# Expert feed-forward: new column order for the gathered token rows, and evenly split hidden halves in the narrow branch, in both layers

A Trainium2 kernel in raw Bass, reviewed for correctness before it was run.

## The reference

~~~python
import numpy as np
import jax
import jax.numpy as jnp
def _softmax(x, axis=-1):
    return jax.nn.softmax(x, axis=axis)
def _gelu(x):
    return jax.nn.gelu(x, approximate=True)
def _silu(x):
    return jax.nn.silu(x)
def _sigmoid(x):
    return jax.nn.sigmoid(x)
def _layernorm(x, axis=-1, eps=1e-05):
    m = jnp.mean(x, axis=axis, keepdims=True)
    v = jnp.var(x, axis=axis, keepdims=True)
    return (x - m) / jnp.sqrt(v + eps)
def _scatter_add(tgt, idx, src, axis=0):
    return tgt.at[idx].add(src)
def _segment_sum(src, seg, n):
    return jax.ops.segment_sum(src, seg, n)
kernel_name = 'mk_xattn_ffn_d2_seqx_r4_8e1316'
def setup_inputs(seed: int=0):
    np.random.seed(seed)
    _w = jnp.asarray
    def _rec_inputs():
        import jax
        import jax.numpy as jnp
        _rk = jax.random.key(seed)
        x = 7.22e-05 + 1 * jax.random.normal(jax.random.fold_in(_rk, 1), (16, 112, 256), jnp.float32)
        _lenS = 112 - jax.random.randint(jax.random.fold_in(_rk, 7), (16,), 0, max(1, 112 // 4) + 1, jnp.int32)
        _lenS2 = 375 - jax.random.randint(jax.random.fold_in(_rk, 8), (16,), 0, max(1, 375 // 4) + 1, jnp.int32)
        _ctx_1024P = jax.random.normal(jax.random.fold_in(_rk, 11), (16, 16, 256), jnp.float32)
        _ctx_1024c = jax.random.dirichlet(jax.random.fold_in(_rk, 511), 0.3 * jnp.ones((16,), jnp.float32), (16, 375))
        _ctx_1024t = jnp.einsum('bsk,bkd->bsd', _ctx_1024c, _ctx_1024P)
        _ctx_1024t = _ctx_1024t * jax.lax.rsqrt(jnp.mean(jnp.square(_ctx_1024t)) + 1e-12) * 0.953939
        ctx_1024 = 4.13588e-05 + 0.999923 * (_ctx_1024t + 0.3 * jax.random.normal(jax.random.fold_in(_rk, 611), (16, 375, 256), jnp.float32))
        _validS = jnp.arange(112)[None, :] < _lenS[:, None]
        _validS2 = jnp.arange(375)[None, :] < _lenS2[:, None]
        _causal = jnp.tril(jnp.ones((112, 112), dtype=bool))
        mask_1x1xSxS2_ff0 = jnp.where(jnp.ones((1, 1, 112, 375), dtype=bool), 0.0, -1000000000.0).astype(jnp.float32)
        mask_BxS_bk1 = jnp.broadcast_to(_validS[:, :], (16, 112))
        return (x, ctx_1024, mask_1x1xSxS2_ff0, mask_BxS_bk1)
    x, ctx_1024, mask_1x1xSxS2_ff0, mask_BxS_bk1 = _rec_inputs()
    def _L0_xattn_setup():
        import jax, jax.numpy as jnp
        import numpy as np
        import math
        B, S, D, H = (4, 512, 256, 16)
        HD = D // H
        key = jax.random.key(seed)
        ks = jax.random.split(key, 7)
        scale = 1.0 / math.sqrt(D)
        return {'q': jax.random.normal(ks[0], (B, S, D), jnp.float32), 'k': jax.random.normal(ks[1], (B, S, D), jnp.float32), 'v': jax.random.normal(ks[2], (B, S, D), jnp.float32), 'mask': jnp.zeros((1, 1, S, S), jnp.float32), 'wq': jax.random.normal(ks[3], (D, D), jnp.float32) * scale, 'wk': jax.random.normal(ks[4], (D, D), jnp.float32) * scale, 'wv': jax.random.normal(ks[5], (D, D), jnp.float32) * scale, 'wo': jax.random.normal(ks[6], (D, D), jnp.float32) * scale}
    _L0_xattn_all = _L0_xattn_setup()
    _L0_xattn_in = {k: v for k, v in _L0_xattn_all.items() if k in ('wq', 'wk', 'wv', 'wo')}
    del _L0_xattn_all
    def _L0_ffn_setup():
        import jax, jax.numpy as jnp
        import numpy as np
        TOP_K = 2
        CAP_FACTOR = 1.25
        def _gelu(x):
            return 0.5 * x * (1.0 + jnp.tanh(jnp.sqrt(2.0 / jnp.pi) * (x + 0.044715 * x ** 3)))
        key = jax.random.key(seed)
        ks = jax.random.split(key, 6)
        B, S, D, F, E = (4, 512, 256, 1024, 8)
        return {'hidden_states': jax.random.normal(ks[0], (B, S, D), dtype=jnp.float32), 'wr': jax.random.normal(ks[1], (E, D), dtype=jnp.float32) * 0.02, 'w1': jax.random.normal(ks[2], (E, D, F), dtype=jnp.float32) * 0.02, 'b1': jnp.zeros((E, F), dtype=jnp.float32), 'w2': jax.random.normal(ks[3], (E, F, D), dtype=jnp.float32) * 0.02, 'b2': jnp.zeros((E, D), dtype=jnp.float32)}
    _L0_ffn_all = _L0_ffn_setup()
    _L0_ffn_in = {k: v for k, v in _L0_ffn_all.items() if k in ('wr', 'w1', 'b1', 'w2', 'b2')}
    del _L0_ffn_all
    def _L1_xattn_setup():
        import jax, jax.numpy as jnp
        import numpy as np
        B, S, D = (16, 512, 256)
        NEG_BIG = 1000000000.0
        key0 = jax.random.key(seed)
        kq, kk, kv, km = jax.random.split(key0, 4)
        query = jax.random.normal(kq, (B, S, D), dtype=jnp.float32)
        key = jax.random.normal(kk, (B, S, D), dtype=jnp.float32)
        value = jax.random.normal(kv, (B, S, D), dtype=jnp.float32)
        mask = jax.random.randint(km, (B, S), 0, 2).astype(jnp.bool_)
        return {'query': query, 'key': key, 'value': value, 'mask': mask}
    _L1_xattn_all = _L1_xattn_setup()
    _L1_xattn_in = {k: v for k, v in _L1_xattn_all.items() if k in ()}
    del _L1_xattn_all
    def _L1_ffn_setup():
        import jax, jax.numpy as jnp
        import numpy as np
        E = 8
        JITTER = 0.01
        def _sparse_mixer_routing(logits):
            top_vals, top_idx = jax.lax.top_k(logits, 2)
            eidx = jnp.arange(logits.shape[-1])
            def _multiplier(thr, base_logits, idx):
                factor = jnp.maximum(jnp.abs(logits), thr)
                mask = (thr - logits) / factor > 2.0 * JITTER
                probs = jax.nn.softmax(jnp.where(mask, -jnp.inf, base_logits), axis=-1)
                return jnp.take_along_axis(probs, idx, axis=-1)
            mult1 = _multiplier(top_vals[:, :1], logits, top_idx[:, :1])
            scat = jnp.where(eidx[None, :] == top_idx[:, :1], -jnp.inf, logits)
            mult2 = _multiplier(top_vals[:, 1:2], scat, top_idx[:, 1:2])
            return (jnp.concatenate([mult1, mult2], axis=-1), top_idx)
        key = jax.random.key(seed)
        ks = jax.random.split(key, 5)
        H, F = (256, 1024)
        scale = 0.02
        return {'hidden_states': jax.random.normal(ks[0], (1, 512, H), jnp.float32), 'gate_w': jax.random.normal(ks[1], (H, E), jnp.float32) * scale, 'w1': jax.random.normal(ks[2], (E, H, F), jnp.float32) * scale, 'w2': jax.random.normal(ks[3], (E, F, H), jnp.float32) * scale, 'w3': jax.random.normal(ks[4], (E, H, F), jnp.float32) * scale}
    _L1_ffn_all = _L1_ffn_setup()
    _L1_ffn_in = {k: v for k, v in _L1_ffn_all.items() if k in ('gate_w', 'w1', 'w2', 'w3')}
    del _L1_ffn_all
    return {'x': x, 'ctx_1024': ctx_1024, 'mask_1x1xSxS2_ff0': mask_1x1xSxS2_ff0, 'mask_BxS_bk1': mask_BxS_bk1, 'L0_xattn_wq': _L0_xattn_in['wq'], 'L0_xattn_wk': _L0_xattn_in['wk'], 'L0_xattn_wv': _L0_xattn_in['wv'], 'L0_xattn_wo': _L0_xattn_in['wo'], 'L0_ffn_wr': _L0_ffn_in['wr'], 'L0_ffn_w1': _L0_ffn_in['w1'], 'L0_ffn_b1': _L0_ffn_in['b1'], 'L0_ffn_w2': _L0_ffn_in['w2'], 'L0_ffn_b2': _L0_ffn_in['b2'], 'L1_ffn_gate_w': _L1_ffn_in['gate_w'], 'L1_ffn_w1': _L1_ffn_in['w1'], 'L1_ffn_w2': _L1_ffn_in['w2'], 'L1_ffn_w3': _L1_ffn_in['w3']}
def reference(x, ctx_1024, mask_1x1xSxS2_ff0, mask_BxS_bk1, L0_xattn_wq, L0_xattn_wk, L0_xattn_wv, L0_xattn_wo, L0_ffn_wr, L0_ffn_w1, L0_ffn_b1, L0_ffn_w2, L0_ffn_b2, L1_ffn_gate_w, L1_ffn_w1, L1_ffn_w2, L1_ffn_w3):
    import jax
    import jax.numpy as jnp
    def _L0_xattn_ref(q, k, v, mask, wq, wk, wv, wo):
        import jax, jax.numpy as jnp
        import numpy as np
        import math
        B, S, D, H = (4, 512, 256, 16)
        HD = D // H
        bsz, seqlen, _ = q.shape
        xq = (q @ wq).reshape(bsz, seqlen, H, HD).transpose(0, 2, 1, 3)
        xk = (k @ wk).reshape(bsz, k.shape[1], H, HD).transpose(0, 2, 1, 3)
        xv = (v @ wv).reshape(bsz, v.shape[1], H, HD).transpose(0, 2, 1, 3)
        scores = jnp.einsum('bhqd,bhkd->bhqk', xq, xk) / math.sqrt(HD)
        scores = scores + mask
        attn = jax.nn.softmax(scores.astype(jnp.float32), axis=-1)
        out = jnp.einsum('bhqk,bhkd->bhqd', attn, xv)
        out = out.transpose(0, 2, 1, 3).reshape(bsz, seqlen, -1)
        return out @ wo
    def _L0_ffn_ref(hidden_states, wr, w1, b1, w2, b2):
        import jax, jax.numpy as jnp
        import numpy as np
        TOP_K = 2
        CAP_FACTOR = 1.25
        def _gelu(x):
            return 0.5 * x * (1.0 + jnp.tanh(jnp.sqrt(2.0 / jnp.pi) * (x + 0.044715 * x ** 3)))
        B, S, D = hidden_states.shape
        E = wr.shape[0]
        x = hidden_states.reshape(-1, D)
        T = x.shape[0]
        logits = x @ wr.T
        vals, idx = jax.lax.top_k(logits, TOP_K)
        sparse = jnp.full((T, E), -jnp.inf, dtype=logits.dtype)
        sparse = sparse.at[jnp.arange(T)[:, None], idx].set(vals)
        gating = jax.nn.softmax(sparse, axis=-1)
        cap = max(8, int(max(1, T * TOP_K // E) * CAP_FACTOR))
        mask = (idx[:, :, None] == jnp.arange(E)).any(axis=1)
        pos = jnp.cumsum(mask.astype(jnp.int32), axis=0) - 1
        keep = mask & (pos < cap)
        slot = jnp.where(keep, pos, cap)
        e_grid = jnp.broadcast_to(jnp.arange(E)[None, :], (T, E))
        t_grid = jnp.broadcast_to(jnp.arange(T)[:, None], (T, E))
        dispatch = jnp.full((E, cap + 1), T, dtype=jnp.int32)
        dispatch = dispatch.at[e_grid, slot].set(t_grid)[:, :cap]
        x_pad = jnp.concatenate([x, jnp.zeros((1, D), x.dtype)], axis=0)
        g_pad = jnp.concatenate([gating, jnp.zeros((1, E), gating.dtype)], axis=0)
        xg = x_pad[dispatch]
        h = _gelu(jnp.einsum('ecd,edf->ecf', xg, w1) + b1[:, None, :])
        y = jnp.einsum('ecf,efd->ecd', h, w2) + b2[:, None, :]
        g = g_pad[dispatch, jnp.arange(E)[:, None]]
        wy = y * g[..., None]
        out = jax.ops.segment_sum(wy.reshape(-1, D), dispatch.reshape(-1), num_segments=T + 1)[:T]
        return out.reshape(B, S, D)
    def _L1_xattn_ref(query, key, value, mask):
        import jax, jax.numpy as jnp
        import numpy as np
        B, S, D = (16, 512, 256)
        NEG_BIG = 1000000000.0
        d = query.shape[-1]
        scale = 1.0 / jnp.sqrt(jnp.asarray(d, dtype=query.dtype))
        e = jnp.einsum('bid,bjd->bij', query, key) * scale
        m = mask.astype(query.dtype)[:, :, None]
        e = e - (1.0 - m) * NEG_BIG
        a = jax.nn.softmax(e, axis=-1)
        return jnp.einsum('bij,bjd->bid', a, value)
    def _L1_ffn_ref(hidden_states, gate_w, w1, w2, w3):
        import jax, jax.numpy as jnp
        import numpy as np
        E = 8
        JITTER = 0.01
        def _sparse_mixer_routing(logits):
            top_vals, top_idx = jax.lax.top_k(logits, 2)
            eidx = jnp.arange(logits.shape[-1])
            def _multiplier(thr, base_logits, idx):
                factor = jnp.maximum(jnp.abs(logits), thr)
                mask = (thr - logits) / factor > 2.0 * JITTER
                probs = jax.nn.softmax(jnp.where(mask, -jnp.inf, base_logits), axis=-1)
                return jnp.take_along_axis(probs, idx, axis=-1)
            mult1 = _multiplier(top_vals[:, :1], logits, top_idx[:, :1])
            scat = jnp.where(eidx[None, :] == top_idx[:, :1], -jnp.inf, logits)
            mult2 = _multiplier(top_vals[:, 1:2], scat, top_idx[:, 1:2])
            return (jnp.concatenate([mult1, mult2], axis=-1), top_idx)
        B, S, H = hidden_states.shape
        x = hidden_states.reshape(-1, H)
        logits = x @ gate_w
        mult, sel = _sparse_mixer_routing(logits)
        w = jnp.sum(mult[:, :, None] * (sel[:, :, None] == jnp.arange(E)[None, None, :]), axis=1)
        h = jax.nn.silu(jnp.einsum('th,ehf->etf', x, w1)) * jnp.einsum('th,ehf->etf', x, w3)
        out = jnp.einsum('etf,efh,te->th', h, w2, w)
        return out.reshape(B, S, H)
    x = x + _L0_xattn_ref(_layernorm(x, axis=-1), ctx_1024, ctx_1024, mask_1x1xSxS2_ff0, L0_xattn_wq, L0_xattn_wk, L0_xattn_wv, L0_xattn_wo)
    x = x + _L0_ffn_ref(_layernorm(x, axis=-1), L0_ffn_wr, L0_ffn_w1, L0_ffn_b1, L0_ffn_w2, L0_ffn_b2)
    x = x + _L1_xattn_ref(_layernorm(x, axis=-1), ctx_1024, ctx_1024, mask_BxS_bk1)
    x = x + _L1_ffn_ref(_layernorm(x, axis=-1), L1_ffn_gate_w, L1_ffn_w1, L1_ffn_w2, L1_ffn_w3)
    return x
_drawn_inputs = setup_inputs
def setup_inputs(seed=0):
    import zlib
    import numpy as np
    out = dict(_drawn_inputs(seed))
    spreads = {'L0_ffn_b1': (0.0, 0.361), 'L0_ffn_b2': (0.0, 0.1)}
    factors = {}
    for name, (base, spread) in spreads.items():
        noise = np.random.default_rng([zlib.crc32(name.encode()), seed]).standard_normal(out[name].shape)
        drawn = base * np.exp(spread * noise) if base else spread * noise
        out[name] = jnp.asarray(drawn.astype(out[name].dtype))
    for name, factor in factors.items():
        out[name] = (out[name] * factor).astype(out[name].dtype)
    return out
~~~

## The kernel before

This version passed the check below.

Parts that the change does not touch are left out, as marked.

~~~python
from contextlib import ExitStack
import concourse.bass as bass
from concourse import mybir
F32 = mybir.dt.float32
F32R = mybir.dt.float32r
I32 = mybir.dt.int32
U8 = mybir.dt.uint8
ALU = mybir.AluOpType
ACT = mybir.ActivationFunctionType
AX = mybir.AxisListType
B, S, D, KEYS = 16, 112, 256, 375
H, HD = 16, 16
E, F = 8, 1024
T = B * S
N = B * H
CAP = 560
NARROW = 448
HALF = 280
ROWS = E * CAP
DUMP = ROWS
CAPX = T
ROWS2 = E * CAPX
RW, RW_ID = 268, 264
KC = 125
KP = 376
NEG_BIG = 1.0e9
EPS = 1e-5
C_ID, C_TRI, C_ONE, C_RANK, C_CAP, C_CAP2, C_I, C_J, C_P, C_N = \
    0, 128, 240, 368, 376, 384, 392, 402, 422, 424
NI, NJ = 10, 20
NR, NR0, NSTG = 10, 1, 4
NCHUNK = 80
XLOADS = ((0, 2), (2, 4), (4, 8), (8, B))
KTERMS, QTERMS = (0, 1, 0), (0, 0, 1)
K_LANDED, Q_LANDED = 16 * 3, 16 * 2 * 3
ROWS_KQ = 96
NPT = 8
NY = 4
# ... lines 39 to 49 left out
def build_kernel(nc, x, ctx_n, ctx_t, mask, bmask, wq, wk, wv, wo, wrt, w1, b1, w2, b2, gw, v1, v2, v3, const, out):
    top = ExitStack()
    with top:
        def sb(name, shape, dt=F32, at=top):
            return at.enter_context(nc.sbuf_tensor(name, shape, dt))
        def sem(name):
            return top.enter_context(nc.semaphore(name))
        def sems(name, n):
            return [sem(f"{name}{i}") for i in range(n)]
        ps = top.enter_context(nc.psum_tensor("ps", [128, 8, 512], F32))
        k_d = nc.dram_tensor("k_scratch", [2, 2 * HD, 2, H // 2, KP], F32)
        q_d = nc.dram_tensor("q_scratch", [2, 2 * HD, 2, H // 2, 2 * S], F32)
        xg_d = nc.dram_tensor("xg_scratch", [ROWS, RW], F32)
        x_d = nc.dram_tensor("x_scratch", [T, D], F32)
        xg2_d = nc.dram_tensor("xg2_scratch", [ROWS2 + 128, RW], F32)
        cst = sb("cst", [128, C_N])
        XF = sb("X", [128, B, D])
        XNF = sb("XN", [128, B, RW])
        X, XN = XF[0:S], XNF[0:S]
# ... lines 69 to 73 left out
        XT = sb("XT", [128, 3, 2, S])
# ... lines 75 to 79 left out
        R = {n: sb("r_" + n, [S, B, E]) for n in ("m", "l2", "pg")}
# ... lines 81 to 91 left out
        WG = sb("WG", [128, NSTG, 1024])
        WH = [sb(f"WH{n}", [128, 1024], F32R) for n in range(NR0)]
        WL = [sb(f"WL{n}", [128, 1024], F32R) for n in range(NR0)]
        B1 = sb("B1", [128, E, 8])
        A = ExitStack()
# ... lines 97 to 100 left out
        CT = sb("CT", [128, 2, 2, KP], at=A)
        CH = sb("CH", [128, 2, KP], F32R, at=A)
        CL = sb("CL", [128, 2, KP], F32R, at=A)
        XH = sb("XH", [128, 2, 2, S], F32R, at=A)
        XL = sb("XL", [128, 2, 2, S], F32R, at=A)
        QHL = sb("QHL", [128, 2, 2, 2 * S], F32R, at=A)
        KHL = sb("KHL", [128, 2, 2, KP], F32R, at=A)
        QH, QL, KH, KL = QHL[:, 0], QHL[:, 1], KHL[:, 0], KHL[:, 1]
        QST = sb("QST", [128, 2, 2, H // 2, 2 * S], F32R, at=A)
        KST = sb("KST", [128, 2, H // 2, KP], F32R, at=A)
        VV = sb("VV", [KC, 2, 3, H, 2 * HD], at=A)
        NS = sb("NS", [S, 4, KEYS], at=A)
        MN = sb("MN", [S, 4], at=A)
        PP = sb("PP", [S, 4, KEYS], at=A)
        PT = sb("PT", [KC, NPT, 3 * S], at=A)
        OT = sb("OT", [128, 2, 8, 32], at=A)
        OS = sb("OS", [128, 2, 8, 1], at=A)
        ON = sb("ON", [128, 8, 2, HD], at=A)
        OR = sb("OR", [128, 2, 128], at=A)
        A.close()
        G = ExitStack()
# ... lines 122 to 124 left out
        def expert_buffers(n):
            at = ExitStack()
            made = [sb(f"{name}{n}", shape, dt, at=at) for name, shape, dt in (
                ("XG", [S, 2, 5, RW], F32), ("XGH", [128, 2, CAP], F32R), ("XGL", [128, 2, CAP], F32R),
                ("HTH", [128, 8, CAP], F32R), ("HTL", [128, 8, CAP], F32R), ("GT", [128, 3, HALF], F32),
                ("YY", [S, NY, D], F32))]
            at.close()
# ... lines 132 to 143 left out
        CN = sb("CN", [KC, 4, 3, D], at=Cx)
        Cx.close()
        ebufs.append(expert_buffers(1))
        G.close()
        W2O, XO, YO = XF[:, 0:8, :], XNF[:, 0, :], XNF[:, 1, 0:D]
        XOT, GO = (XNF[:, n, 0:w].rearrange("p (k s) -> p k s", k=2) for n, w in ((2, 256), (3, 2 * E)))
        HO = XNF[:, 4:8, 0:256].rearrange("p a (b s) -> p a b s", b=2)
        WAF, WBF = (v.rearrange("p a b -> p (a b)")[:, 0:2048] for v in (XF[:, 8:16, :], XNF[:, 8:16, :]))
        WA, WB = (v.rearrange("p (k f) -> p k f", k=2) for v in (WAF, WBF))
# ... lines 153 to 159 left out
        w_hi, w_lo, negm_done = sem("w_hi"), sem("w_lo"), sem("negm_done")
        wh_done, wl_dve, wl_pool = sem("wh_done"), sem("wl_dve"), sem("wl_pool")
        ch_done, cl_done, xh_done, xl_done, qh_done, ql_done, kh_done, kl_done, v_done = (sem(n) for n in (
            "ch_done", "cl_done", "xh_done", "xl_done", "qh_done", "ql_done", "kh_done", "kl_done", "v_done"))
        d_qst, d_kst, d_qw, d_kw, stack_z = sems("d_qst", 2), sems("d_kst", 2), sem("d_qw"), sem("d_kw"), sem("stack_z")
        qk_done, min_done, exp_done, pt_done, cp_done, pv_done, pvo_done, orm_done, xadd_done = (sem(n) for n in (
            "qk_done", "min_done", "exp_done", "pt_done", "cp_done", "pv_done", "pvo_done", "orm_done", "xadd_done"))
        var1, rs1, xn1, eps = (sem(n) for n in ("var1", "rs1", "xn1", "eps"))
        var2, rs2, xn2, xt2, lg2 = (sem(n) for n in ("var2", "rs2", "xn2", "xt2", "lg2"))
        rv, r_pg, r_sel, r_ms, r_dif, r_exp, r_dest, r_gate, r_fl = (sem(n) for n in (
            "rv", "r_pg", "r_sel", "r_ms", "r_dif", "r_exp", "r_dest", "r_gate", "r_fl"))
        d_sc = sems("d_sc", 8)
        d_xg, d_xg_first, d_b2 = sems("d_xg", 2), sems("d_xg_first", 2), sem("d_b2")
        xgh, xgl, h_mm, g_act, hh, hl_dve, hl_pool, y_mm, y_out = ([sem(f"{n}_{l}") for l in (0, 1)] for n in (
            "xgh", "xgl", "h_mm", "g_act", "hh", "hl_dve", "hl_pool", "y_mm", "y_out"))
        g_mul = sem("g_mul")
        d_add0, d_add, y_gated = sems("d_add0", NY), sems("d_add", NY), sem("y_gated")
        d_xd, d_xl, d_c2, d_cn, d_o = sem("d_xd"), sems("d_xl", len(XLOADS)), sems("d_c2", 4), sems("d_cn", 4), sem("d_o")
        var3, rs34, xn3, xt3, sc3, min3, exp3, rc3, pt3, cp3, pv3 = (sem(n) for n in (
            "var3", "rs34", "xn3", "xt3", "sc3", "min3", "exp3", "rc3", "pt3", "cp3", "pv3"))
        res3, var4, xn4, xt4, lg4 = (sem(n) for n in ("res3", "var4", "xn4", "xt4", "lg4"))
        o_n, o_flag = sem("o_n"), sem("o_flag")
        d_ow = sems("d_ow", 5)
        o_xt, o_mm, o_g, o_h, o_h2, o_y = (sem(n) for n in ("o_xt", "o_mm", "o_g", "o_h", "o_h2", "o_y"))
        class Chain:
            n, at, eps = 0, 0, 0
        banks = Banks()
        def wl_of(n):
            return (wl_pool, n // 4 + 1) if n % 4 == 3 else (wl_dve, n // 4 * 3 + n % 4 + 1)
        def ring_free(n):
            m = n - NR
            if m < 4 * E:
                return (h_mm[0], 16 * (m // 4 + 1)) if m % 4 < 2 else (y_mm[0], 5 * (m // 4 + 1))
            m -= 4 * E
            return (h_mm[1], 32 * (m // 6 + 1)) if m % 6 < 4 else (y_mm[1], 5 * (m // 6 + 1))
        def row_done(layer, n):
            return (d_add0, d_add)[layer][n % NY], 16 * (n // NY + 1)
        def stacked(slots, n):
            return slots[n % 2], (K_LANDED if slots is d_kst else Q_LANDED) * (n // 2 + 1)
        def hl_of(gi):
            return gi // 2 + 1, (gi + 1) // 2
        chunk_src = []
        for ex in range(E):
            chunk_src += [w1[ex, k * 128:(k + 1) * 128, :] for k in range(2)]
            chunk_src += [w2[ex, k * 512:(k + 1) * 512, :].rearrange("(k p) f -> p k f", p=128) for k in range(2)]
        for ex in range(E):
            for v in (v1, v3):
                chunk_src += [v[ex, k * 128:(k + 1) * 128, :] for k in range(2)]
            chunk_src += [v2[ex, k * 512:(k + 1) * 512, :].rearrange("(k p) f -> p k f", p=128) for k in range(2)]
        def side_chunk(layer, ex, hf, f):
            if layer == 0 and ex == 0:
                at = {(0, 1): 5, (0, 3): 6, (0, 5): 7, (1, 1): 8, (1, 3): 9}
                return at.get((hf, f))
            n = (4 * ex if layer == 0 else 4 * E + 6 * ex) + 8 + hf
            return n if f == 3 and n < NCHUNK else None
        def chunk(c):
            return WH[c % NR], WL[c % NR]
        def batch_order():
            return [divmod(n, H) for n in range(N + 3 * H)]
        def logits_step(b):
            return divmod(H * (b + 2) + 1 if b < B - 2 else H * (b + 1) + H - 1, H)
        def after_logits(step, n):
            return next((b for b in range(B) if H * logits_step(b)[0] + logits_step(b)[1] + n == H * step[0] + step[1]), None)
        def counts_due(step, n=0):
            late = {3: H * B + 7, 4: H * (B + 1) + 8}
            at = {c: late.get(c, H * (b0 + nb + 1) + 11) for c, (b0, nb) in enumerate(CHUNKS0)}
            return next((c for c in at if at[c] + n == H * step[0] + step[1]), None)
        def ends_chunk(b):
            return next((i for i, (b0, nb) in enumerate(CHUNKS0) if b0 + nb - 1 == b), None)
        def ends_chunk1(b):
            return next((i for i, (b0, nb) in enumerate(CHUNKS1) if b0 + nb - 1 == b), None)
        flat = lambda v: v.rearrange("p b e -> p (b e)")
        def three(out_ap, pairs, e):
            steps = [(l[i], r[j]) for l, r in pairs for i, j in ((0, 0), (0, 1), (1, 0))]
            for n, (l, r) in enumerate(steps):
                m = e.matmul(out_ap, l, r, start=n == 0, stop=n == len(steps) - 1)
            return m
        def pe_bank(e, key, *freed_by):
            bk, before = banks.use(key, freed_by)
# ... lines 239 to 262 left out
        def pe_attention0(e):
# ... lines 264 to 269 left out
            def project_q(p):
# ... lines 271 to 275 left out
                for g in range(2):
                    m = three(ps[:, bk, g * 2 * S:(g + 1) * 2 * S],
                              [((wqh[:, k, g * 128:(g + 1) * 128], wql[:, k, g * 128:(g + 1) * 128]), (xh[:, k, :], xl[:, k, :]))
                               for k in range(2)], e)
                m.then_inc(full(bk), 1)
            def project_k(b, g):
# ... lines 282 to 284 left out
                e.wait_ge(cl_done, b + 1)
                three(ps[:, bk, 0:KP], [((wkh[:, k, g * 128:(g + 1) * 128], wkl[:, k, g * 128:(g + 1) * 128]),
                                         (CH[:, k, :], CL[:, k, :])) for k in range(2)], e).then_inc(full(bk), 1)
            def project_v(b, c):
                bk = pe_bank(e, ("v", b, c), v_done, 3 * b + c + 1)
                if b == 0:
                    e.wait_ge(w_lo, 3)
                three(ps[0:KC, bk, 0:D], [((CH[:, k, c * KC:(c + 1) * KC], CL[:, k, c * KC:(c + 1) * KC]),
                                           (wvh[:, k, :], wvl[:, k, :])) for k in range(2)], e).then_inc(full(bk), 1)
            def project_out(b):
# ... lines 295 to 365 left out
                    project_v(b + 1, (4, 6, 7).index(h))
                if b + 2 < B:
                    if h in (12, 14):
                        project_k(b + 2, (h - 12) // 2)
                if b % 2 and b + 3 < B:
                    if h in (9, 10):
                        project_x(b + 3 + h - 9)
                    if h == 15:
                        project_q(b // 2 + 2)
                if 1 <= b <= B:
                    if h == 8:
                        project_out(b - 1)
                    if h == 13:
                        route_x(b - 1)
                if after_logits((b, h), 0) is not None:
                    route_logits(after_logits((b, h), 0))
                if counts_due((b, h)) is not None:
                    route_counts(counts_due((b, h)))
        def pe_flags(e, layer):
            bk = pe_bank(e, ("fl", layer), r_fl, layer + 1)
            c = (len(CHUNKS0), len(CHUNKS1))[layer]
            e.wait_ge(r_ms, len(CHUNKS0) * layer + c)
            e.matmul(ps[0:1, bk, 0:E], cst[0:S, C_ONE:C_ONE + 1], msum[:, c - 1, :], start=True, stop=True).then_inc(full(bk), 1)
        def pe_experts(e, layer, between=None):
            base, per, mats = (0, 4, 1) if layer == 0 else (4 * E, 6, 2)
            XG, XGH, XGL, HTH, HTL, GT, YY = ebufs[layer]
            def transposes(ex, c0):
                u, n = ex % 2, min(2, 5 - c0)
                bk = pe_bank(e, ("g", layer, ex, c0), xgl[layer], 3 * ex + c0 // 2 + 1)
                if ex or c0 == 0:
                    e.wait_ge(d_xg[u], 16 * (ex // 2 + 1) + 16 * 4 * layer)
                else:
                    e.wait_ge(d_xg_first[c0 // 2 - 1], 16 * (layer + 1))
                for c in range(c0, c0 + n):
                    for k in range(2):
                        o = (c - c0) * S + k * n * S
                        t = e.transpose(ps[:, bk, o:o + S], XG[:, u, c, k * 128:(k + 1) * 128], ident[0:S, 0:S])
                t.then_inc(full(bk), 1)
            def hidden(ex, hf, width):
                cols = slice(hf * HALF, hf * HALF + width)
                for f in range(8):
                    for w in range(mats):
                        un = ((ex * 2 + hf) * 8 + f) * mats + w
                        bk = un % 4
                        if un >= 4:
                            if layer == 0:
                                e.wait_ge(g_act[0], un - 3)
                            elif w == 0:
                                e.wait_ge(g_act[1], (un - 4) // 2 + 1)
                            else:
                                e.wait_ge(g_mul, (un - 4) // 2 + 1)
                        if layer == 1 and ex == E - 1 and hf == 0 and f < 2:
                            e.wait_ge(o_h, 8)
                        pairs = []
                        for k in range(2):
                            c = base + per * ex + 2 * w + k
                            hi, lo = chunk(c)
                            if hf == 0 and f == 0:
                                e.wait_ge(*wl_of(c))
                            pairs.append(((hi[:, f * 128:(f + 1) * 128], lo[:, f * 128:(f + 1) * 128]), (XGH[:, k, cols], XGL[:, k, cols])))
                        three(ps[:, bk, 0:width], pairs, e).then_inc(h_mm[layer], 1)
            def rows_out(ex, c, full):
                n = 5 * ex + c
                bk = 4 + n % 2
                if n >= 2:
                    e.wait_ge(y_out[layer], n - 1)
                if layer == 1 and ex == E - 1 and c == 0:
                    e.wait_ge(o_y, 1)
                if c == 0:
                    for k in range(2):
                        e.wait_ge(*wl_of(base + per * ex + per - 2 + k))
                if c in (0, 2):
                    by_dve, by_pool = hl_of((ex * 2 + c // 2) * 8 + 7)
                    e.wait_ge(hl_dve[layer], by_dve)
                    e.wait_ge(hl_pool[layer], by_pool)
                pairs = []
                for k in range(8):
                    hi, lo = chunk(base + per * ex + per - 2 + k // 4)
                    o = slice((k % 4) * D, (k % 4 + 1) * D)
                    pairs.append(((HTH[:, k, c * S:(c + 1) * S], HTL[:, k, c * S:(c + 1) * S]), (hi[:, o], lo[:, o])))
                if full:
                    three(ps[0:S, bk, 0:D], pairs, e).then_inc(y_mm[layer], 1)
                else:
                    e.matmul(ps[0:S, bk, 0:D], pairs[7][0][0], pairs[7][1][0], start=True, stop=True).then_inc(y_mm[layer], 1)
            for c0 in (0, 2, 4):
                transposes(0, c0)
            for ex in range(E):
                if ex == 0:
                    e.wait_ge(r_fl, layer + 1)
                e.wait_ge(xgl[layer], 3 * ex + 2)
                hidden(ex, 0, HALF)
                e.wait_ge(xgl[layer], 3 * (ex + 1))
                with e.If(e.value_load(fl[0:1, layer, ex:ex + 1], min_val=0, max_val=1)):
                    hidden(ex, 1, HALF)
                with e.Else():
                    hidden(ex, 1, NARROW - HALF)
                for c in range(4):
                    if ex + 1 < E and c in (0, 2):
                        transposes(ex + 1, c)
                    rows_out(ex, c, True)
                if ex + 1 < E:
                    transposes(ex + 1, 4)
                with e.If(e.value_load(fl[0:1, layer, ex:ex + 1], min_val=0, max_val=1)):
                    rows_out(ex, 4, True)
                with e.Else():
                    rows_out(ex, 4, False)
                if between and ex == E - 2:
                    between()
        def pe_attention1(e):
            def queries(b):
                bk = pe_bank(e, ("x3", b), xt3, b + 1)
                e.wait_ge(xn3, b + 1)
                pe_x_transposes(e, XN[:, b, :], bk).then_inc(full(bk), 1)
            def scores(b):
                e.wait_ge(xt3, b + 1)
                e.wait_ge(d_c2[b % 4], 16 * (b // 4 + 1))
                if b >= 2:
                    e.wait_ge(min3, b - 1)
                for k in range(2):
                    m = e.matmul(ps[0:S, b % 2, 0:KEYS], XT3[:, b % 2, k, :], CT2[:, b % 4, k, :], start=k == 0, stop=k == 1)
                m.then_inc(sc3, 1)
            def transposes(b):
                e.wait_ge(exp3, b + 1)
                if b >= 2:
                    e.wait_ge(cp3, b - 1)
                for c in range(3):
                    t = e.transpose(ps[0:KC, 2 + b % 2, c * S:(c + 1) * S], PP2[:, b % 2, c * KC:(c + 1) * KC], ident[0:S, 0:S])
                t.then_inc(pt3, 1)
            def values(b):
                e.wait_ge(cp3, b + 1)
                e.wait_ge(d_cn[b % 4], 16 * (b // 4 + 1))
                if b >= 2:
                    e.wait_ge(res3, b - 1)
                for c in range(3):
                    m = e.matmul(ps[0:S, 4 + b % 2, 0:D], PT2[:, b % 2, c * S:(c + 1) * S], CN[:, b % 4, c, :], start=c == 0, stop=c == 2)
# ... lines 501 to 641 left out
            context_hi(1)
            for g in range(2):
                k_hi(1, g)
            for b in (2, 3):
                x_hi(b)
            q_hi(1)
            for b, h in batch_order():
                n = b * H + h
                if 0 <= n - 4 < N:
                    head_copy(n - 4)
                if 0 <= n - 2 < N:
                    head_exp(n - 2)
                if b and b % 2 == 0 and b + 2 < B and h == 0:
                    q_hi(b // 2 + 1)
                if b + 1 < B and h in (5, 7, 8):
                    v_out(b + 1, (5, 7, 8).index(h))
                if b + 2 < B:
                    if h == 9:
                        context_hi(b + 2)
                    if h in (13, 15):
                        k_hi(b + 2, (h - 13) // 2)
                if b % 2 and b + 3 < B and h in (10, 11):
                    x_hi(b + 3 + h - 10)
                if 1 <= b <= B and h == 14:
                    x2_out(b - 1)
                if after_logits((b, h), 1) is not None:
                    logits_out(after_logits((b, h), 1))
                if counts_due((b, h), 1) is not None:
                    gate_exp(counts_due((b, h), 1))
                if 8 <= b < 8 + NR0 and h == 13:
                    act_weights_hi(e, b - 8)
        def act_experts(e, layer, between=None):
            base, per = (0, 4) if layer == 0 else (4 * E, 6)
            XG, XGH, XGL, HTH, HTL, GT, YY = ebufs[layer]
            def gathered_hi(ex, c0):
                n = min(2, 5 - c0)
                bk = ready(e, ("g", layer, ex, c0))
                if ex:
                    e.wait_ge(h_mm[layer], 16 * (1 + layer) * ex)
                e.activation(XGH[:, :, c0 * S:(c0 + n) * S], ps[:, bk, 0:2 * n * S].rearrange("p (k s) -> p k s", k=2),
                             ACT.Copy).then_inc(xgh[layer], 1)
            def activated(gi):
                ex, f = gi // 16, gi % 8
                e.wait_ge(h_mm[layer], (1 + layer) * gi + 1)
                if gi >= 3:
                    by_dve, by_pool = hl_of(gi - 3)
                    e.wait_ge(hl_dve[layer], by_dve)
                    if by_pool:
                        e.wait_ge(hl_pool[layer], by_pool)
                if layer == 0:
                    e.activation(GT[:, gi % 3, :], ps[:, gi % 4, 0:HALF], ACT.Gelu_apprx_tanh,
                                 bias=B1[:, ex, f:f + 1]).then_inc(g_act[0], 1)
                else:
                    e.activation(GT[:, gi % 3, :], ps[:, 2 * gi % 4, 0:HALF], ACT.Silu).then_inc(g_act[1], 1)
            def rows_gated(ex, c):
                n = 5 * ex + c
                y = YY[:, n % NY, :]
                e.wait_ge(y_out[0], n + 1)
                e.activation(y, y, ACT.Copy, scale=XG[:, ex % 2, c, D + ex:D + ex + 1]).then_inc(y_gated, 1)
            if layer == 0:
                for n in range(NR0, NR0 + NSTG):
                    act_weights_hi(e, n)
                e.wait_ge(d_small_x2, 80)
                e.activation(epsm[:, 0:1], B1[0:S, 0, 0:1], ACT.Gelu_apprx_tanh)
            for c0 in (0, 2, 4):
                gathered_hi(0, c0)
            for ex in range(E):
                for hf in range(2):
                    for f in range(8):
                        activated((ex * 2 + hf) * 8 + f)
                        n = side_chunk(layer, ex, hf, f)
                        if n is not None:
                            act_weights_hi(e, n)
                last = layer == 0 and ex == E - 1
                for c in range(per - 2 if last else 0):
                    act_weights_hi(e, base + per * ex + 10 + c)
                for c in range(5):
                    if ex + 1 < E and c in (0, 2, 4):
                        gathered_hi(ex + 1, c)
# ... lines 721 to 820 left out
        def dve_lists(e, layer, c):
            b0, nb = (CHUNKS0, CHUNKS1)[layer][c]
            sl = slice(b0, b0 + nb)
            sel, d = R2["sel"][:, :, sl, :], R2["d"][:, :, sl, :]
            m, l2, pg = (R[n][:, sl, :] for n in ("m", "l2", "pg"))
            MX, TQ = mx[:, :, sl, :], tq[:, :, sl, :]
# ... lines 827 to 865 left out
        def dve_gates0(e, c):
            b0, nb = CHUNKS0[c]
            sl = slice(b0, b0 + nb)
            sel, x2 = R2["sel"][:, :, sl, :], R2["x"][:, :, sl, :]
            MX, GA = mx[:, :, sl, :], gate[:, :, sl, :]
# ... lines 871 to 890 left out
        def dve_gates1(e, c):
            b0, nb = CHUNKS1[c]
            sl = slice(b0, b0 + nb)
            two = lambda v: v.unsqueeze(1).broadcast_to([S, 2, nb, E])
            cols2 = lambda v: v.broadcast_to([S, 2, nb, E])
# ... lines 896 to 942 left out
        def advance(routes, n=1, in_turn=False):
            for _ in range(n):
                for r in list(routes):
                    if r.step(routes):
                        if in_turn:
                            routes.remove(r)
                            routes.append(r)
                        break
        def advance_pairs(routes, n):
# ... lines 952 to 958 left out
        def dve_flags(e, layer):
            bk = ready(e, ("fl", layer))
            e.tensor_scalar(fl[0:1, layer, :], ps[0:1, bk, 0:E], float(NARROW), None, ALU.is_gt).then_inc(r_fl, 1)
        def dve_stats(e, i, b, var_sem):
            dve_step(e.bn_stats(out=st6[:, i, :], in_=X[:, b, :]))
# ... lines 964 to 968 left out
        def dve_attention0(e):
            def weights_lo(i):
                hi, lo = ((wkh, wkl), (wqh, wql), (wvh, wvl))[i]
                e.wait_ge(w_hi, i + 1)
                e.tensor_tensor(lo[:], wst[:, i, :, :], hi[:], ALU.subtract).then_inc(w_lo, 1)
            def context_lo(b):
                e.wait_ge(ch_done, b + 1)
# ... lines 976 to 1068 left out
                    k_lo(b + 2, 0)
                if 1 <= b and b + 1 < B and h == 0:
                    k_lo(b + 1, 1)
                if b % 2 and b + 3 < B:
                    if h in (2, 3):
                        stats1(b + 1 + h)
                    if h in (11, 12):
                        x_lo(b + 3 + h - 11)
                if 1 <= b <= B:
                    if h == 5:
                        values_turned(b - 1)
                    if h == 6:
                        values_scaled(b - 1)
                    if h == 7:
                        values_returned(b - 1)
                    if h == 9:
                        x_added(b - 1)
                if after_logits((b, h), 2) is not None and ends_chunk(after_logits((b, h), 2)) is not None:
                    c = ends_chunk(after_logits((b, h), 2))
                    routes += [Route(dve_lists(e, 0, c)), Route(dve_gates0(e, c))]
                if counts_due((b, h), 1) is not None:
                    placed.add(("cs", 0, counts_due((b, h), 1)))
                if counts_due((b, h), 2) is not None:
                    placed.add(("gate", 0, counts_due((b, h), 2)))
                if 8 <= b < 8 + NR0 and h == 14:
                    dve_weights_lo(e, b - 8)
                advance(routes, 2 if n < N else 0 if (b, h) in ((B, 5), (B, 6), (B, 9)) else 4 if n < N + 8 else 12, n >= N)
                if 1 <= b <= B and h == 9 and b == B:
                    dve_normed(e, 2 + (b - 1) % 2, b - 1, rs2, b, xn2)
            while routes:
                advance(routes, 1, True)
        def dve_experts(e, layer, between=None):
            base, per = (0, 4) if layer == 0 else (4 * E, 6)
            XG, XGH, XGL, HTH, HTL, GT, YY = ebufs[layer]
            def lo(n):
                if n % 4 != 3 and n < NCHUNK:
                    dve_weights_lo(e, n)
            def gathered_lo(ex, c0):
                n = min(2, 5 - c0)
                o = slice(c0 * S, (c0 + n) * S)
                bk = 6 + banks.at["g", layer, ex, c0][0]
                e.wait_ge(xgh[layer], 3 * ex + c0 // 2 + 1)
                e.tensor_tensor(XGL[:, :, o], ps[:, bk, 0:2 * n * S].rearrange("p (k s) -> p k s", k=2), XGH[:, :, o],
                                ALU.subtract).then_inc(xgl[layer], 1)
            def halves(gi):
                ex, f = gi // 16, gi % 8
                cols = slice(gi // 8 % 2 * HALF, (gi // 8 % 2 + 1) * HALF)
                g = GT[:, gi % 3, :]
                e.wait_ge(g_act[layer], gi + 1)
                if layer == 1:
                    e.wait_ge(h_mm[1], 2 * gi + 2)
                    e.tensor_tensor(g, ps[:, 2 * gi % 4 + 1, 0:HALF], g, ALU.mult).then_inc(g_mul, 1)
                    e.wait_ge(g_mul, gi + 1)
                if ex:
                    e.wait_ge(y_mm[layer], 5 * ex)
                e.tensor_copy(HTH[:, f, cols], g).then_inc(hh[layer], 1)
                if gi % 2 == 0:
                    e.wait_ge(hh[layer], gi + 1)
                    e.tensor_tensor(HTL[:, f, cols], g, HTH[:, f, cols], ALU.subtract).then_inc(hl_dve[layer], 1)
            def rows_done(ex, c):
                n = 5 * ex + c
                u = ex % 2
                e.wait_ge(y_mm[layer], n + 1)
                if layer == 0:
                    if c == 0:
                        e.wait_ge(d_b2, 16 * max(2, ex + 1))
                    if n >= NY:
                        e.wait_ge(*row_done(0, n - NY))
                    e.tensor_tensor(YY[:, n % NY, :], ps[0:S, 4 + n % 2, 0:D], B2[:, u, :], ALU.add).then_inc(y_out[0], 1)
                else:
                    if n >= NY:
                        e.wait_ge(*row_done(1, n - NY))
                    e.tensor_scalar(YY[:, n % NY, :], ps[0:S, 4 + n % 2, 0:D], XG[:, u, c, D + ex:D + ex + 1], None,
                                    ALU.mult).then_inc(y_out[1], 1)
            if layer == 0:
                for d in range(2):
                    e.wait_ge(d_sc[2 * (B - 1) % 8 + d], 16 * 4)
                for n in range(NR0, NR0 + NSTG):
                    lo(n)
            for c0 in (0, 2, 4):
                gathered_lo(0, c0)
            for ex in range(E):
                for hf in range(2):
                    for f in range(8):
                        halves((ex * 2 + hf) * 8 + f)
                        n = side_chunk(layer, ex, hf, f - 2)
                        if n is not None:
                            lo(n)
                last = layer == 0 and ex == E - 1
                for c in range(5):
                    if ex + 1 < E and c in (0, 2, 4):
                        gathered_lo(ex + 1, c)
                    if c < per - 2 and last:
                        lo(base + per * ex + 10 + c)
                    rows_done(ex, c)
                    if c < per - 2 and not last:
                        lo(base + per * ex + 10 + c)
                if between and ex == E - 2:
                    between()
# ... lines 1168 to 1343 left out
        def pool_experts(e, layer, between=None):
            base, per = (0, 4) if layer == 0 else (4 * E, 6)
            XG, XGH, XGL, HTH, HTL, GT, YY = ebufs[layer]
            def lo(n):
                if n % 4 == 3 and n < NCHUNK:
                    pool_weights_lo(e, n)
            def halves_lo(gi):
                ex, f = gi // 16, gi % 8
                cols = slice(gi // 8 % 2 * HALF, (gi // 8 % 2 + 1) * HALF)
                e.wait_ge(hh[layer], gi + 1)
                e.tensor_tensor(HTL[:, f, cols], GT[:, gi % 3, :], HTH[:, f, cols], ALU.subtract).then_inc(hl_pool[layer], 1)
            def rows_added(ex, c):
                n = 5 * ex + c
# ... lines 1357 to 1369 left out
            if layer == 0:
                for n in range(NR0, NR0 + NSTG):
                    lo(n)
            for ex in range(E):
                for hf in range(2):
                    for f in range(8):
                        if f % 2:
                            halves_lo((ex * 2 + hf) * 8 + f)
                        n = side_chunk(layer, ex, hf, f - 2)
                        if n is not None:
                            lo(n)
                last = layer == 0 and ex == E - 1
                for c in range(per - 2 if last else 0):
                    lo(base + per * ex + 10 + c)
                for c in range(5):
                    rows_added(ex, c)
                    if c < per - 2 and not last:
                        lo(base + per * ex + 10 + c)
                if between and ex == E - 2:
                    between()
        def pool_attention1(e):
            def roots(t):
# ... lines 1392 to 1396 left out
                i = (t - 1) % 2
                cols = slice(4 + i if new else 6 + i, 7 + i if old else 5 + i, 2)
                if t > 2:
                    e.wait_ge(rs34, t - 2)
                e.tensor_scalar(rs[:, cols], st2[:, cols, 1], EPS, None, ALU.add).then_inc(eps, 1)
                Chain.eps += 1
                e.wait_ge(eps, Chain.eps)
                half = epsm[:, 1:2].broadcast_to([S, 2]) if new and old else epsm[:, 1:2]
                e.tensor_tensor(rs[:, cols], rs[:, cols], half, ALU.pow).then_inc(rs34, 1)
            sent = 0
            for t in range(1, B + 9):
# ... lines 1408 to 1559 left out
        def sp_experts(e, layer):
            base, per = (0, 4) if layer == 0 else (4 * E, 6)
            XG, XGH, XGL, HTH, HTL, GT, YY = ebufs[layer]
            src, pitch = ((xg_d, CAP), (xg2_d, CAPX))[layer]
            def gathered(ex):
# ... lines 1565 to 1571 left out
                pieces = ((0, 5, d_xg[u]),) if ex else ((0, 2, d_xg[0]), (2, 4, d_xg_first[0]), (4, 5, d_xg_first[1]))
                for c0, c1, landed in pieces:
                    e.dma_start(XG[:, u, c0:c1, :], src.ap()[ex * pitch + c0 * S:ex * pitch + c1 * S, :].rearrange("(c p) d -> p c d", p=S)).then_inc(landed, 16)
                if layer == 0:
                    if ex >= 2:
# ... lines 1577 to 1589 left out
            for ex in range(E):
                if 0 < ex < E - 1:
                    gathered(ex + 1)
                for hf in range(2):
                    sp_chunk(e, base + per * ex + 12 + hf)
                if layer == 0:
                    cleared_rest(ex)
                if layer == 0 and ex == E - 1:
                    e.wait_ge(h_mm[0], 16 * E)
                    context_t(e, 0)
                    context_t(e, 1)
# ... lines 1601 to 1696 left out
def kernel(x, ctx_1024, mask_1x1xSxS2_ff0, mask_BxS_bk1, L0_xattn_wq, L0_xattn_wk, L0_xattn_wv, L0_xattn_wo,
# ... lines 1698 to 1713 left out
    aps = [nc.dram_tensor("in_" + n, a.shape, mybir.dt.from_np(a.dtype), kind="ExternalInput").ap()
           for n, a in arrays.items()]
    out = nc.dram_tensor("out_0", (B, S, D), F32, kind="ExternalOutput").ap()
# ... lines 1717 to 1720 left out
~~~

## The change

The five 112-row pieces of an expert's tokens are placed in `XGH`, `XGL`, `HTH` and `HTL` in the order 0, 1, 4, 2, 3. The optional fifth piece then straddles the boundary between the two 280-column halves. An expert with at most 448 rows computes 224 columns in each half, instead of 280 and 168. Its first half can start once pieces 0 and 1 are split into high and low parts, and its second half once pieces 2 and 3 are; neither of the narrow branch's `xgl` waits is for the fifth piece.

~~~diff
--- before.py
+++ after.py
@@ -195,8 +195,11 @@
         def row_done(layer, n):
             return (d_add0, d_add)[layer][n % NY], 16 * (n // NY + 1)
         def stacked(slots, n):
             return slots[n % 2], (K_LANDED if slots is d_kst else Q_LANDED) * (n // 2 + 1)
+        def row_cols(c, n=1):
+            o = (0, S, 3 * S, 4 * S, 2 * S)[c]
+            return slice(o, o + n * S)
         def hl_of(gi):
             return gi // 2 + 1, (gi + 1) // 2
         chunk_src = []
         for ex in range(E):
@@ -401,9 +404,10 @@
                         o = (c - c0) * S + k * n * S
                         t = e.transpose(ps[:, bk, o:o + S], XG[:, u, c, k * 128:(k + 1) * 128], ident[0:S, 0:S])
                 t.then_inc(full(bk), 1)
             def hidden(ex, hf, width):
-                cols = slice(hf * HALF, hf * HALF + width)
+                c0 = hf * (HALF - width)
+                cols = slice(hf * HALF + c0, hf * HALF + c0 + width)
                 for f in range(8):
                     for w in range(mats):
                         un = ((ex * 2 + hf) * 8 + f) * mats + w
                         bk = un % 4
@@ -422,9 +426,9 @@
                             hi, lo = chunk(c)
                             if hf == 0 and f == 0:
                                 e.wait_ge(*wl_of(c))
                             pairs.append(((hi[:, f * 128:(f + 1) * 128], lo[:, f * 128:(f + 1) * 128]), (XGH[:, k, cols], XGL[:, k, cols])))
-                        three(ps[:, bk, 0:width], pairs, e).then_inc(h_mm[layer], 1)
+                        three(ps[:, bk, c0:c0 + width], pairs, e).then_inc(h_mm[layer], 1)
             def rows_out(ex, c, full):
                 n = 5 * ex + c
                 bk = 4 + n % 2
                 if n >= 2:
@@ -441,9 +445,9 @@
                 pairs = []
                 for k in range(8):
                     hi, lo = chunk(base + per * ex + per - 2 + k // 4)
                     o = slice((k % 4) * D, (k % 4 + 1) * D)
-                    pairs.append(((HTH[:, k, c * S:(c + 1) * S], HTL[:, k, c * S:(c + 1) * S]), (hi[:, o], lo[:, o])))
+                    pairs.append(((HTH[:, k, row_cols(c)], HTL[:, k, row_cols(c)]), (hi[:, o], lo[:, o])))
                 if full:
                     three(ps[0:S, bk, 0:D], pairs, e).then_inc(y_mm[layer], 1)
                 else:
                     e.matmul(ps[0:S, bk, 0:D], pairs[7][0][0], pairs[7][1][0], start=True, stop=True).then_inc(y_mm[layer], 1)
@@ -451,15 +455,17 @@
                 transposes(0, c0)
             for ex in range(E):
                 if ex == 0:
                     e.wait_ge(r_fl, layer + 1)
-                e.wait_ge(xgl[layer], 3 * ex + 2)
-                hidden(ex, 0, HALF)
-                e.wait_ge(xgl[layer], 3 * (ex + 1))
                 with e.If(e.value_load(fl[0:1, layer, ex:ex + 1], min_val=0, max_val=1)):
+                    e.wait_ge(xgl[layer], 3 * (ex + 1))
+                    hidden(ex, 0, HALF)
                     hidden(ex, 1, HALF)
                 with e.Else():
-                    hidden(ex, 1, NARROW - HALF)
+                    e.wait_ge(xgl[layer], 3 * ex + 1)
+                    hidden(ex, 0, NARROW // 2)
+                    e.wait_ge(xgl[layer], 3 * ex + 2)
+                    hidden(ex, 1, NARROW // 2)
                 for c in range(4):
                     if ex + 1 < E and c in (0, 2):
                         transposes(ex + 1, c)
                     rows_out(ex, c, True)
@@ -677,9 +683,9 @@
                 n = min(2, 5 - c0)
                 bk = ready(e, ("g", layer, ex, c0))
                 if ex:
                     e.wait_ge(h_mm[layer], 16 * (1 + layer) * ex)
-                e.activation(XGH[:, :, c0 * S:(c0 + n) * S], ps[:, bk, 0:2 * n * S].rearrange("p (k s) -> p k s", k=2),
+                e.activation(XGH[:, :, row_cols(c0, n)], ps[:, bk, 0:2 * n * S].rearrange("p (k s) -> p k s", k=2),
                              ACT.Copy).then_inc(xgh[layer], 1)
             def activated(gi):
                 ex, f = gi // 16, gi % 8
                 e.wait_ge(h_mm[layer], (1 + layer) * gi + 1)
@@ -1104,9 +1110,9 @@
                 if n % 4 != 3 and n < NCHUNK:
                     dve_weights_lo(e, n)
             def gathered_lo(ex, c0):
                 n = min(2, 5 - c0)
-                o = slice(c0 * S, (c0 + n) * S)
+                o = row_cols(c0, n)
                 bk = 6 + banks.at["g", layer, ex, c0][0]
                 e.wait_ge(xgh[layer], 3 * ex + c0 // 2 + 1)
                 e.tensor_tensor(XGL[:, :, o], ps[:, bk, 0:2 * n * S].rearrange("p (k s) -> p k s", k=2), XGH[:, :, o],
                                 ALU.subtract).then_inc(xgl[layer], 1)
~~~

## The check

The check is the build for the chip, then a run in the instruction-level simulator with its race detector on. The run must end, and the outputs must be finite and agree with the reference within bounds. The ways it can end:

A. it passes
B. a data race: two accesses to the same memory (SBUF, PSUM or DRAM) that nothing orders, a PSUM bank conflict among them
C. a semaphore race: a wait that different increments can meet, or an increment or clear that is not ordered with a wait and can change what the wait sees
D. deadlock or hang: instructions wait on each other for ever, whether the build finds the cycle, the simulator stops, or the run times out
E. NaN or inf turns up in an output or on the way
F. wrong values: finite, but they differ from the reference by more than the check allows
G. a read of memory that was never written or still holds another tile's data, or an access out of bounds
H. the build refuses the kernel: no space, an operand or instruction that the hardware rules do not allow, or a check of the builder such as low-precision accumulation
I. the chip stops the program with an error

## The review, before the run

**Column map.** `row_cols` gives pieces 0..4 the starts 0, 112, 336, 448, 224.
- The two-piece slices are 0:224 (`c0=0`) and 336:560 (`c0=2`). Piece 4 is 224:336. Together they cover 560 columns without overlap.
- `gathered_hi`, `gathered_lo` and `rows_out` all use the map.
- Wide: `c0 = hf * (HALF - width)` is 0, so nothing shifts.
- Narrow: half 0 covers 0:224. Half 1 has `c0 = 56` and covers 336:560, written to `ps[:, bk, 56:280]`. That matches `HTH[:, f, 280:560]` after `halves`. Safe.

**`HTH` readiness.** `rows_out` waits for half 0 at `c == 0` and for half 1 at `c == 2`. Pieces 0 and 1 lie wholly in half 0, and pieces 2 and 3 in half 1. Piece 4 comes after both. Safe.

**`xgl` counts.** DVE increments three times per expert, in the order 0, 2, 4. The narrow waits `3 * ex + 1` and `3 * ex + 2` cover exactly the columns read. The wide branch waits for all three.

**`XGH`/`XGL` reuse without the third wait.**
- `gathered_hi(ex+1, ·)` waits for `h_mm` at 16·(1+layer)·(ex+1), so all PE reads are finished.
- For piece 4, DVE's last read of `XGH` is covered if the two transpose banks alternate: the bank of `(ex+1, 2)` was last used by `(ex, 4)` and is freed at `xgl >= 3*ex+3`. ACT follows that bank's full signal.
- PE increments 8 or 16 units per half in either branch, so `h_mm`, `g_act` and `g_mul` totals do not change. No new cycle of waits appears.

**Build rules.** Widths 224 and 280 fit one bank, and offset 56 is element aligned. Waits inside `e.If` already existed in `hidden`.

**Unwritten PSUM columns: the least trusted place.** ACT still reads the full width on 128 partitions: `ps[:, gi % 4, 0:HALF]`. Previously `hidden(ex, 0, HALF)` ran unconditionally first. It filled 0:280 of banks 0..3 on every partition before any narrow half could leave a tail. That guarantee is gone.

If expert 0 of layer 0 is narrow, units 0..7 write only 0:224 of banks 0..3. Columns 224:280 then hold whatever preceded the experts.
- The 128-partition projections in attention 0 go through `pe_bank`, which `6 + banks.at[...]` places in banks 6 and 7.
- The lower banks most likely hold scores on `0:S`, 112 partitions, and transposed probabilities on `0:KC`, 125 partitions. The shapes of `NS` and `PT`, and the bank use in `pe_attention1`, point to this.
- On that layout partitions 112..127 of banks 0 and 1, and 125..127 of banks 2 and 3, have never been written at 224:280.
- The Trainium skill's PSUM page says an opening matmul clears status bits over the bank but not data, so it does not initialise the tail.

The very first Gelu would then read unwritten PSUM, which the simulator holds as NaN. `halves` would carry it into `HTH[:, f, 224:280]`. `rows_out(ex, 4, False)` multiplies `pairs[7]`, which includes those columns. Dropping the padded rows at the scatter would not prevent the bad read.

Whether this happens depends on the count. There are 1792·2 assignments over 8 experts, a mean of exactly 448, which is the threshold of `ALU.is_gt` with `float(NARROW)`. Expert 0 is therefore close to an even chance of being narrow. No visible line clears banks 0..3; an omitted full PSUM clear would close the matter.

**Later narrow experts.** They read finite leftovers. Half 1 of any earlier expert wrote 224:280, and half 0 wrote 0:56. Layer 1 inherits finite data from layer 0 and attention 1. The leftovers affect only piece 4, which is padding when the count is at most 448.

**Numerics.** The valid rows use the same three-product sums. No loss of accuracy.

Chances: A 0.33, B 0.04, C 0.01, D 0.02, E 0.20, F 0.03, G 0.35, H 0.01, I 0.01.

Forecast: G

## The result

The version read memory that it had not written, or went out of bounds.

~~~text
RuntimeError: Attempt to read data for psum tensor ps (id: 1) accessed memory that's partially uninitialized
~~~

## The repair

A later version passed the same check. Against the failing version:

~~~diff
--- before.py
+++ after.py
@@ -445,18 +445,23 @@
                 pairs = []
                 for k in range(8):
                     hi, lo = chunk(base + per * ex + per - 2 + k // 4)
                     o = slice((k % 4) * D, (k % 4 + 1) * D)
                     pairs.append(((HTH[:, k, row_cols(c)], HTL[:, k, row_cols(c)]), (hi[:, o], lo[:, o])))
                 if full:
                     three(ps[0:S, bk, 0:D], pairs, e).then_inc(y_mm[layer], 1)
                 else:
                     e.matmul(ps[0:S, bk, 0:D], pairs[7][0][0], pairs[7][1][0], start=True, stop=True).then_inc(y_mm[layer], 1)
+            if layer == 0:
+                e.wait_ge(min_done, N)
+                e.wait_ge(cp_done, N)
+                for bk in range(4):
+                    e.matmul(ps[:, bk, NARROW // 2:HALF], ident, cst[:, 0:HALF - NARROW // 2], start=True, stop=True)
             for c0 in (0, 2, 4):
                 transposes(0, c0)
             for ex in range(E):
                 if ex == 0:
                     e.wait_ge(r_fl, layer + 1)
                 with e.If(e.value_load(fl[0:1, layer, ex:ex + 1], min_val=0, max_val=1)):
                     e.wait_ge(xgl[layer], 3 * (ex + 1))
                     hidden(ex, 0, HALF)
                     hidden(ex, 1, HALF)
~~~

## Why

**The fault.** The narrow branch now computes its first half over fewer columns than the next engine reads. Before the change, `hidden(ex, 0, HALF)` ran for every expert, outside the branch. The change moves it into `e.If` and puts `hidden(ex, 0, NARROW // 2)` in `e.Else()`. The reader keeps its width: `e.activation(GT[:, gi % 3, :], ps[:, gi % 4, 0:HALF], ACT.Gelu_apprx_tanh,`.

**Order of events for a narrow expert 0 in layer 0.**
- `mats` is 1, so the units of half 0 are `un` = 0..7, in banks 0..3 twice over.
- `c0 = hf * (HALF - width)` is 0 for half 0, so each unit writes `ps[:, bk, 0:224]` on 128 partitions.
- `activated(0)` waits for `h_mm[0]` to reach 1. That wait is met, and ACT then reads bank 0, columns 0:280, on all 128 partitions.
- Columns 224:280 hold only what the steps before the experts, attention 0 among them, left in the bank. Where they left nothing, the bytes were never written. The tool says "partially uninitialized", which fits a read that is 224 columns good with a tail that is not fully written.

Half 1 is not the cause. It writes `c0:c0 + width`, which is 56:280, and half 0 has already filled 0:56 of all four banks.

**Why it had passed before.** The unconditional `hidden(ex, 0, HALF)` filled 0:280 of banks 0..3 on every partition for expert 0. A later narrow half, 168 columns wide, left a tail that was old but written. That line also initialised the banks, and the change removed this for narrow experts.

It follows that expert 0 of layer 0 was narrow in the checked run. A wide one would have filled all four banks to column 280 before any later reader came.

**The repair.** All added lines belong to it.
- `e.matmul(ps[:, bk, NARROW // 2:HALF], ident, cst[:, 0:HALF - NARROW // 2], start=True, stop=True)` writes columns 224:280 of banks 0..3 on all partitions. The data is a slice of the constants, beginning at `C_ID` = 0.
- It needs no increment of its own. PE finishes matmuls in program order, so the first `h_mm[0]` increment comes after it.
- `e.wait_ge(min_done, N)` and `e.wait_ge(cp_done, N)` write nothing. By their names they hold the matmul until attention 0's last readers of those banks are done. Removing them is not run.
- `if layer == 0` suffices. By layer 1 the columns 0:280 of all four banks have been written.

This cures the unwritten read: the bytes really are written, in order, before the reader. It does not make the tail meaningful. The values go through `GT` into columns 224:280 of `HTH` and `HTL`, which `row_cols` gives to piece 4. A narrow expert has no kept rows there, and its `rows_out(ex, 4, False)` was already a filler product before the change.

**Not settled.** The message names the tensor `ps`, but no engine, bank, column or partition. The bank use of attention 0 is in lines left out. That the missing bytes lie from partition 112 or 125 upward is therefore inference, though the repair writes those columns alone and passed, which fixes the tail as the place.

## On a chip

Probably no harm to the result: each output row of `rows_out` depends on its own column of `HTH`, so the tail reaches only piece 4, which is padding in a narrow expert; how those rows are finally added lies in lines left out. The Trainium skill's PSUM page says that a fresh process reads zeros and that data otherwise persists from the kernel before, so the chip would compute on leftovers without an error. Nothing was run on a chip.

## The review in hindsight

The review named the fault and the right letter. The deciding step was to compare the writer's new width with the reader's old one: `ps[:, gi % 4, 0:HALF]` against units that write only 0:224. It then asked what had filled the tail before, and found that `hidden(ex, 0, HALF)` had run "unconditionally first". It also cleared half 1 and later experts correctly.

One part did not come about. It followed a NaN on into `HTH` and gave E a chance of 0.20, but the simulator refused the read itself. Its account of which partitions were unwritten rested on the shapes of `NS` and `PT` and on the bank use in `pe_attention1`, and was marked as likely; the message does not confirm that part. The large chance left on A reflected the two things it could not see: the count of expert 0 and a possible clear of the banks.

## What to carry to other kernels

When a write is made narrower, list every reader of that buffer and compare the widths; a reader that keeps the full width now depends on what was there before. When an unconditional full-width write moves into a branch, ask whether it also initialised the buffer, and trace the first trip through the other branch. A matmul with `start=True` does not initialise the rest of its PSUM bank: the Trainium skill's PSUM page says it clears status bits, not data. In this simulator, even filler columns whose results are not used must be written before an activation such as this one reads them.
